# A change to a kernel

A Trainium2 kernel in raw Bass. Each change is traced through the code before it is run; then its result is given, and at the end why.

## The inputs

From the reference program:

~~~python
kernel_name = 'mk_cond_resid_d2_seqx_r4_6943b0'
_drawn_inputs = setup_inputs
def setup_inputs(seed: int=0):
    np.random.seed(seed)
    _w = jnp.asarray
    def _rec_inputs():
        import jax
        import jax.numpy as jnp
        _rk = jax.random.key(seed)
        x = -7.109e-05 + 0.9999 * jax.random.normal(jax.random.fold_in(_rk, 1), (128, 64, 1024), jnp.float32)
        _lenS = 64 - jax.random.randint(jax.random.fold_in(_rk, 7), (128,), 0, max(1, 64 // 4) + 1, jnp.int32)
        _lenS2 = 64 - jax.random.randint(jax.random.fold_in(_rk, 8), (128,), 0, max(1, 64 // 4) + 1, jnp.int32)
        itok_B_0_15 = jax.random.randint(jax.random.fold_in(_rk, 11), (128,), 0, 16, jnp.int32)
        itok_B_4_50 = jax.random.randint(jax.random.fold_in(_rk, 12), (128,), 4, 51, jnp.int32)
        return (x, itok_B_0_15, itok_B_4_50)
    x, itok_B_0_15, itok_B_4_50 = _rec_inputs()
    def _L0_cond_setup():
        import jax, jax.numpy as jnp
        import numpy as np
        NUM_CONDITIONS = 16
        IN_CH = 64
        OUT_CH = 64
        B = 64
        T = 1024
        key = jax.random.key(seed)
        k_x, k_w, k_c = jax.random.split(key, 3)
        x = jax.random.normal(k_x, (B, IN_CH, T), dtype=jnp.float32)
        bound = float(np.sqrt(6.0 / IN_CH))
        weights = jax.random.uniform(k_w, (NUM_CONDITIONS, IN_CH, OUT_CH), dtype=jnp.float32, minval=-bound, maxval=bound)
        condition = jax.random.randint(k_c, (B,), 0, NUM_CONDITIONS, dtype=jnp.int64)
        return {'x': x, 'weights': weights, 'condition': condition}
    _L0_cond_all = _L0_cond_setup()
    _L0_cond_in = {k: v for k, v in _L0_cond_all.items() if k in ('weights',)}
    del _L0_cond_all
    def _L1_cond_setup():
        import jax, jax.numpy as jnp
        import numpy as np
        RANK = 16
        ALPHA = 16.0
        SCALING = ALPHA / RANK
        key = jax.random.key(seed)
        k1, k2, k3, k4 = jax.random.split(key, 4)
        batch, n_tok, d_in, d_out, n_adapters, rank = (8, 512, 1024, 1024, 64, RANK)
        x = jax.random.normal(k1, (batch, n_tok, d_in), dtype=jnp.float32)
        A = jax.random.normal(k2, (n_adapters, d_out, rank), dtype=jnp.float32) * 0.02
        B = jax.random.normal(k3, (n_adapters, rank, d_in), dtype=jnp.float32)
        adapter_ids = jax.random.randint(k4, (batch,), 0, n_adapters, dtype=jnp.int32)
        return {'x': x, 'A': A, 'B': B, 'adapter_ids': adapter_ids}
    _L1_cond_all = _L1_cond_setup()
    _L1_cond_in = {k: v for k, v in _L1_cond_all.items() if k in ('A', 'B')}
    del _L1_cond_all
    return {'x': x, 'itok_B_0_15': itok_B_0_15, 'itok_B_4_50': itok_B_4_50, 'L0_cond_weights': _L0_cond_in['weights'], 'L1_cond_A': _L1_cond_in['A'], 'L1_cond_B': _L1_cond_in['B']}
def setup_inputs(seed=0):
    import zlib
    import numpy as np
    out = dict(_drawn_inputs(seed))
    spreads = {}
    factors = {}
    for name, (base, spread) in spreads.items():
        noise = np.random.default_rng([zlib.crc32(name.encode()), seed]).standard_normal(out[name].shape)
        drawn = base * np.exp(spread * noise) if base else spread * noise
        out[name] = jnp.asarray(drawn.astype(out[name].dtype))
    for name, factor in factors.items():
        out[name] = (out[name] * factor).astype(out[name].dtype)
    return out
~~~

## The kernel

This version passes the check below.

~~~python
from contextlib import ExitStack
import concourse.bass as bass
from concourse import mybir
F32 = mybir.dt.float32
I32 = mybir.dt.int32
ALU = mybir.AluOpType
AX_X = mybir.AxisListType.X
P = 128
A_AFTER_B = ((0,), (1, 2), (3, 4, 5), (6,))
UNROLL = 4
A_RAWS = 4
M_AT, B_AT, A_AT = range(3)
BUSY_BEFORE_B = (18, 4, 8, 18)
BUSY_BEFORE_PAIR = (8, 8, 4)
def wait(engine, semaphore, value):
    if not isinstance(value, int) or value > 0:
        engine.wait_ge(semaphore, value)
def cond_lora_kernel(nc, x, cond_ids, adapter_ids, cond_w, lora_a, lora_b, out):
    BATCH, C, T = x.shape
    CONDS = cond_w.shape[0]
    ADAPTERS, _, R = lora_a.shape
    PAIRS = BATCH // 2
    CHUNKS = T // P
    BANK = 512
    HALVES = T // BANK
    PER_SLAB = C // R
    SLABS = ADAPTERS // PER_SLAB
    PER_GROUP = P // R
    GROUPS = ADAPTERS // PER_GROUP
    QUADS = 4
    assert 2 * C == P and 2 * R * QUADS == P and CHUNKS == 2 * QUADS and HALVES == 2
    assert PAIRS % UNROLL == 0 and CONDS * C == T
    a_loads = lora_a.rearrange("(g e q) (w s) r -> g (q w) e (s r)", q=QUADS, e=2, s=32)
    b_loads = lora_b.rearrange("(l g a) r t -> l (a r) g t", g=2, a=PER_GROUP)
    x_pairs = x.rearrange("(n a) c t -> n a c t", a=2)
    out_pairs = out.rearrange("(n a) c t -> n (a c) t", a=2)
    with ExitStack() as ctx:
        def sb(name, shape, dtype=F32):
            return ctx.enter_context(nc.sbuf_tensor(name, shape, dtype))
        def sem(name):
            return ctx.enter_context(nc.semaphore(name))
        at_table = sb("at_table", [P, SLABS, T])
        bt_table = sb("bt_table", [P, CHUNKS, ADAPTERS, R])
        m_table = sb("m_table", [P, CONDS, C])
        ident = sb("ident", [P, P])
        ident4 = sb("ident4", [P, 2 * R])
        ident2 = sb("ident2", [P, C])
        ids = sb("ids", [1, 2, BATCH], I32)
        offsets = sb("offsets", [1, 3, BATCH], I32)
        cond_row = sb("cond_row", [1, BATCH], I32)
        group_row = sb("group_row", [1, BATCH], I32)
        slab_row = sb("slab_row", [1, BATCH], I32)
        ids_all = sb("ids_all", [P, BATCH], I32)
        in_slab = sb("in_slab", [P, BATCH], I32)
        slab_mask = sb("slab_mask", [P, PAIRS, PER_SLAB])
        a_raw = sb("a_raw", [P, A_RAWS, 2, 32 * R])
        b_raw = sb("b_raw", [P, 2, 2, T])
        moving = sb("moving", [P, UNROLL, 2, T])
        weights = sb("weights", [P, UNROLL, 2, C])
        b_pair = sb("b_pair", [P, UNROLL, CHUNKS, 2, R])
        x_t = sb("x_t", [P, 2, CHUNKS, P])
        result = sb("result", [P, UNROLL, T])
        bx_parts = sb("bx_parts", [P, P])
        bx_spread = sb("bx_spread", [P, PER_SLAB, R])
        bank = [ctx.enter_context(nc.psum_tensor(f"bank{k}", [P, BANK], F32)) for k in range(8)]
        out_bank = bank[0:4]
        xt_bank = bank[4:6]
        parts_bank = bank[6]
        spread_bank = bank[7]
        bx_cols = spread_bank[:, 0:R]
        h_cols = spread_bank[:, P : P + C]
        ids_in = sem("ids_in")
        ids_all_in = sem("ids_all_in")
        w_in = sem("w_in")
        clamped = sem("clamped")
        offsets_ready = sem("offsets_ready")
        mask_steps = sem("mask_steps")
        ident_steps = sem("ident_steps")
        ident_ready = sem("ident_ready")
        ident2_ready = sem("ident2_ready")
        ident4_ready = sem("ident4_ready")
        m_table_ready = sem("m_table_ready")
        a_raw_in = [sem(f"a_raw_in{k}") for k in range(A_RAWS)]
        b_raw_in = [sem(f"b_raw_in{k}") for k in range(2)]
        b_turned = sem("b_turned")
        b_moved = sem("b_moved")
        a_turned = sem("a_turned")
        a_lower = sem("a_lower")
        a_upper = sem("a_upper")
        x_in = [sem(f"x_in{k}") for k in range(UNROLL)]
        stored = [sem(f"stored{k}") for k in range(UNROLL)]
        last_stored = sem("last_stored")
        xt_done = sem("xt_done")
        xt_moved = sem("xt_moved")
        b_staged = sem("b_staged")
        m_staged = sem("m_staged")
        slab_staged = sem("slab_staged")
        parts_done = sem("parts_done")
        parts_moved = sem("parts_moved")
        bx_done = sem("bx_done")
        spread_ready = sem("spread_ready")
        h_done = sem("h_done")
        h_moved = sem("h_moved")
        out_done = sem("out_done")
        out_moved = sem("out_moved")
        block = ctx.enter_context(nc.Block())
        def pairs(engine, step, first=0, last=0):
            turns = PAIRS // UNROLL
            for turn in range(first):
                for slot in range(UNROLL):
                    step(turn * UNROLL + slot, slot, turn)
            with engine.Fori(first, turns - last) as turn:
                for slot in range(UNROLL):
                    step(turn * UNROLL + slot, slot, turn)
            for turn in range(turns - last, turns):
                for slot in range(UNROLL):
                    step(turn * UNROLL + slot, slot, turn)
        def place(engine, kind, batch, last):
            return nc.values_load(
                offsets[:, kind, bass.ds(batch, 1)], engines=[engine], min_val=0, max_val=last,
                skip_runtime_bounds_check_because="the ids are clamped before the places are worked out",
            )
        @block.sync
        def _(sp):
            def load_b(n):
                k = n % 2
                wait(sp, b_turned, (n - 1) * 4)
                sp.dma_start(b_raw[:, k, :, :], b_loads[n]).then_inc(b_raw_in[k], 16)
            def load_a(g):
                k = g % A_RAWS
                wait(sp, a_turned, g - A_RAWS + 1)
                sp.dma_start(a_raw[:, k, :, :], a_loads[g]).then_inc(a_raw_in[k], 16)
            def load_x(pair, slot, turn):
                wait(sp, out_done, (pair - UNROLL + 1) * HALVES)
                sp.dma_start(moving[0:C, slot, 0, :], x_pairs[pair, 0]).then_inc(x_in[slot], 16)
                sp.dma_start(moving[C:P, slot, 1, :], x_pairs[pair, 1]).then_inc(x_in[slot], 16)
            def store(pair, slot, turn):
                sp.wait_ge(out_moved, (pair + 1) * HALVES)
                sp.dma_start(out_pairs[pair], result[:, slot, :]).then_inc(stored[slot], 16)
            for n, groups in enumerate(A_AFTER_B):
                load_b(n)
                for g in groups:
                    load_a(g)
            load_x(0, 0, 0)
            load_a(GROUPS - 1)
            for slot in range(1, UNROLL):
                load_x(slot, slot, 0)
            with sp.Fori(1, PAIRS // UNROLL) as turn:
                for slot in range(UNROLL):
                    load_x(turn * UNROLL + slot, slot, turn)
                    store((turn - 1) * UNROLL + slot, slot, turn)
            for slot in range(UNROLL - 1):
                store(PAIRS - UNROLL + slot, slot, 0)
            for half in range(HALVES):
                sp.wait_ge(out_moved, (PAIRS - 1) * HALVES + half + 1)
                cols = slice(half * BANK, (half + 1) * BANK)
                sp.dma_start(out_pairs[PAIRS - 1][:, cols], result[:, UNROLL - 1, cols]).then_inc(last_stored, 16)
            for slot in range(UNROLL):
                sp.wait_ge(stored[slot], 16 * (PAIRS // UNROLL - (slot == UNROLL - 1)))
            sp.wait_ge(last_stored, 16 * HALVES)
        @block.gpsimd
        def _(pool):
            nc.gpsimd.memset(ident[:, :], 0.0).then_inc(ident_steps, 1)
            pool.wait_ge(ident_steps, 1)
            nc.gpsimd.affine_select(
                out=ident[:, :], in_=ident[:, :], compare_op=ALU.not_equal, fill=1.0, base=0,
                pattern=[[-1, P]], channel_multiplier=1,
            ).then_inc(ident_ready, 1)
            pool.wait_ge(ident2_ready, 1)
            pool.wait_ge(w_in, 16)
            for n, rows in enumerate((slice(C, P), slice(0, C))):
                wait(pool, m_table_ready, n)
                nc.gpsimd.tensor_tensor(
                    m_table[rows, :, :], m_table[0:C, :, :],
                    ident2[0:C, :].unsqueeze(1).to_broadcast([C, CONDS, C]), ALU.add,
                ).then_inc(m_table_ready, 1)
            pool.wait_ge(offsets_ready, 3)
            def stage(pair, slot, turn):
                at = [place(mybir.EngineType.Pool, B_AT, 2 * pair + h, (ADAPTERS - 1) * R) for h in range(2)]
                if isinstance(pair, int) and pair == 0:
                    pool.wait_ge(b_moved, 2 * GROUPS)
                wait(pool, parts_done, pair - UNROLL + 1)
                for h in range(2):
                    nc.gpsimd.tensor_copy(
                        b_pair[:, slot, :, h, :],
                        bt_table[:, :, :, :].rearrange("p j a r -> p j (a r)")[:, :, bass.ds(at[h], R)],
                    ).then_inc(b_staged, 1)
            pairs(pool, stage, first=1)
        @block.scalar
        def _(act):
            act.dma_start(ids[:, 0, :], cond_ids.rearrange("(o n) -> o n", o=1)).then_inc(ids_in, 16)
            act.dma_start(ids[:, 1, :], adapter_ids.rearrange("(o n) -> o n", o=1)).then_inc(ids_in, 16)
            act.dma_start(ids_all[:, :], adapter_ids.partition_broadcast(P)).then_inc(ids_all_in, 16)
            act.dma_start(m_table[0:C, :, :], cond_w.rearrange("w c d -> c w d")).then_inc(w_in, 16)
            def copy_upper(g):
                act.wait_ge(a_turned, g + 1)
                nc.scalar.copy(at_table[C:P, 2 * g + 1, :], at_table[0:C, 2 * g, :]).then_inc(a_upper, 1)
            def move_b(g, u):
                act.wait_ge(b_turned, 2 * g + u + 1)
                nc.scalar.copy(
                    bt_table[:, 4 * u : 4 * u + 4, g * PER_GROUP : (g + 1) * PER_GROUP, :].rearrange(
                        "p j a r -> p j (a r)"
                    ),
                    bank[(2 * g + u) % 8][:, :].rearrange("p (j c) -> p j c", c=P),
                ).then_inc(b_moved, 1)
            def move_x(pair, slot, half):
                act.wait_ge(xt_done, 2 * pair + half + 1)
                nc.scalar.copy(
                    x_t[:, slot % 2, :, half * C : half * C + C],
                    xt_bank[half][:, :].rearrange("p (j c) -> p j c", c=C),
                ).then_inc(xt_moved, 1)
            def move_out(pair, slot, half):
                act.wait_ge(out_done, HALVES * pair + half + 1)
                nc.scalar.copy(
                    result[:, slot, half * BANK : (half + 1) * BANK], out_bank[2 * (slot % 2) + half][:, :]
                ).then_inc(out_moved, 1)
            def stage_m(pair, slot):
                m = m_table[:, :, :].rearrange("p w d -> p (w d)")
                at = [place(mybir.EngineType.Activation, M_AT, 2 * pair + h, (CONDS - 1) * C) for h in range(2)]
                wait(act, out_done, (pair - UNROLL + 1) * HALVES)
                nc.scalar.copy(weights[0:C, slot, 0, :], m[0:C, bass.ds(at[0], C)]).then_inc(m_staged, 1)
                nc.scalar.copy(weights[C:P, slot, 1, :], m[C:P, bass.ds(at[1], C)]).then_inc(m_staged, 1)
            def move(pair, slot, turn):
                ahead = (slot + 2) % UNROLL
                last = isinstance(pair, int) and pair + 2 >= PAIRS
                wait(act, stored[slot], 16 * turn)
                move_out(pair, slot, 0)
                if not last:
                    move_x(pair + 2, ahead, 0)
                    move_x(pair + 2, ahead, 1)
                    stage_m(pair + 2, ahead)
                move_out(pair, slot, 1)
            for n, groups in enumerate(A_AFTER_B):
                for g in (2 * n, 2 * n + 1):
                    for u in range(2):
                        move_b(g, u)
                for g in groups:
                    copy_upper(g)
            act.wait_ge(offsets_ready, 3)
            act.wait_ge(m_table_ready, 2)
            stage_m(0, 0)
            for half in range(2):
                move_x(0, 0, half)
            copy_upper(GROUPS - 1)
            for half in range(2):
                move_x(1, 1, half)
            stage_m(1, 1)
            pairs(act, move, first=1, last=1)
        @block.vector
        def _(dve):
            dve.wait_ge(ident_ready, 1)
            nc.vector.tensor_tensor(ident2[:, :], ident[:, 0:C], ident[:, C:P], ALU.add).then_inc(ident2_ready, 1)
            dve.wait_ge(ident2_ready, 1)
            nc.vector.tensor_tensor(
                ident4[:, :], ident2[:, 0 : 2 * R], ident2[:, 2 * R : 4 * R], ALU.add
            ).then_inc(ident4_ready, 1)
            def turn_a(g):
                dve.wait_ge(a_raw_in[g % A_RAWS], 16 * (g // A_RAWS + 1))
                nc.vector.transpose(
                    at_table[:, 2 * g, :].rearrange("p (w s) -> p s w", s=32),
                    a_raw[:, g % A_RAWS, :, :].rearrange("p e (s r) -> p s e r", r=R),
                ).then_inc(a_turned, 1)
                dve.wait_ge(a_turned, g + 1)
                nc.vector.tensor_copy(at_table[0:C, 2 * g + 1, :], at_table[C:P, 2 * g, :]).then_inc(a_lower, 1)
            turn_a(0)
            dve.wait_ge(ids_in, 32)
            adapter = ids[:, 1, :]
            nc.vector.tensor_scalar(cond_row[:, :], ids[:, 0, :], 0, CONDS - 1, ALU.max, ALU.min).then_inc(clamped, 1)
            nc.vector.tensor_scalar(adapter, adapter, 0, ADAPTERS - 1, ALU.max, ALU.min).then_inc(clamped, 1)
            dve.wait_ge(clamped, 2)
            nc.vector.tensor_scalar(offsets[:, M_AT, :], cond_row[:, :], C, None, ALU.mult).then_inc(offsets_ready, 1)
            nc.vector.tensor_scalar(offsets[:, B_AT, :], adapter, R, None, ALU.mult).then_inc(offsets_ready, 1)
            nc.vector.tensor_scalar(group_row[:, :], adapter, -PER_GROUP, None, ALU.bitwise_and).then_inc(clamped, 1)
            nc.vector.tensor_scalar(slab_row[:, :], adapter, 2, None, ALU.bitwise_and).then_inc(clamped, 1)
            dve.wait_ge(clamped, 4)
            of_even = slab_row[:, :].rearrange("o (n h) -> o h n", h=2)[:, 0]
            nc.vector.tensor_scalar(of_even, of_even, 2, None, ALU.bitwise_xor).then_inc(clamped, 1)
            nc.vector.tensor_scalar(group_row[:, :], group_row[:, :], 2 * T // PER_GROUP, None, ALU.mult).then_inc(clamped, 1)
            dve.wait_ge(clamped, 6)
            nc.vector.tensor_scalar(slab_row[:, :], slab_row[:, :], T // 2, None, ALU.mult).then_inc(clamped, 1)
            dve.wait_ge(clamped, 7)
            nc.vector.tensor_tensor(offsets[:, A_AT, :], group_row[:, :], slab_row[:, :], ALU.add).then_inc(offsets_ready, 1)
            turn_a(1)
            dve.wait_ge(ids_all_in, 16)
            nc.vector.tensor_scalar(ids_all[:, :], ids_all[:, :], 0, ADAPTERS - 1, ALU.max, ALU.min).then_inc(mask_steps, 1)
            dve.wait_ge(mask_steps, 1)
            nc.vector.tensor_scalar(in_slab[:, :], ids_all[:, :], 5, None, ALU.bitwise_and).then_inc(mask_steps, 1)
            dve.wait_ge(mask_steps, 2)
            own = in_slab[:, :].rearrange("p (n h) -> p h n", h=2)
            for h in range(2):
                rows = slice(h * C, h * C + C)
                for k, bits in enumerate((0, 4, 1, 5)):
                    nc.vector.tensor_scalar(slab_mask[rows, :, k], own[rows, h, :], bits, None, ALU.is_equal).then_inc(
                        mask_steps, 1
                    )
            dve.wait_ge(mask_steps, 2 + 2 * PER_SLAB)
            for g in range(2, GROUPS):
                turn_a(g)
            def slab_place(pair, h):
                return place(mybir.EngineType.DVE, A_AT, 2 * pair + h, (SLABS - 1) * T)
            def stage_slab(pair, slot, h, at):
                rows = slice(C, P) if h == 0 else slice(0, C)
                if isinstance(pair, int) and pair == 0:
                    dve.wait_ge(a_upper if h == 0 else a_lower, GROUPS)
                wait(dve, out_done, (pair - UNROLL + 1) * HALVES)
                nc.vector.tensor_copy(
                    moving[rows, slot, h, :], at_table[rows, :, :].rearrange("p s t -> p (s t)")[:, bass.ds(at, T)]
                ).then_inc(slab_staged, 1)
            def parts(pair):
                dve.wait_ge(parts_done, pair + 1)
                nc.vector.tensor_copy(bx_parts[:, :], parts_bank[:, 0:P]).then_inc(parts_moved, 1)
            def spread(pair):
                dve.wait_ge(bx_done, pair + 1)
                for h in range(2):
                    rows = slice(h * C, h * C + C)
                    nc.vector.tensor_tensor(
                        bx_spread[rows, :, :],
                        bx_cols[rows, :].unsqueeze(1).to_broadcast([C, PER_SLAB, R]),
                        slab_mask[rows, bass.ds(pair, 1), :].rearrange("p o k -> p (o k)").unsqueeze(2).to_broadcast(
                            [C, PER_SLAB, R]
                        ),
                        ALU.mult,
                    ).then_inc(spread_ready, 1)
            def move_h(pair, slot):
                dve.wait_ge(h_done, pair + 1)
                nc.vector.tensor_copy(weights[C:P, slot, 0, :], h_cols[C:P, :]).then_inc(h_moved, 1)
                nc.vector.tensor_copy(weights[0:C, slot, 1, :], h_cols[0:C, :]).then_inc(h_moved, 1)
            def step(pair, slot, turn):
                ahead = (slot + 1) % UNROLL
                static = isinstance(pair, int)
                if static and pair + 1 >= PAIRS:
                    return
                parts(pair + 1)
                spread(pair + 1)
                more = not static or pair + 2 < PAIRS
                if more:
                    at = [slab_place(pair + 2, h) for h in range(2)]
                move_h(pair + 1, ahead)
                if more:
                    for h in range(2):
                        stage_slab(pair + 2, (slot + 2) % UNROLL, h, at[h])
            dve.wait_ge(offsets_ready, 3)
            at = [slab_place(0, h) for h in range(2)]
            parts(0)
            stage_slab(0, 0, 1, at[1])
            spread(0)
            stage_slab(0, 0, 0, at[0])
            move_h(0, 0)
            at = [slab_place(1, h) for h in range(2)]
            for h in range(2):
                stage_slab(1, 1, h, at[h])
            pairs(dve, step, first=1, last=1)
        @block.tensor
        def _(pe):
            pe.wait_ge(ident_ready, 1)
            def keep_busy(free_bank, products):
                for _ in range(products):
                    nc.tensor.transpose(free_bank[:, 0:P], ident[:, :], ident[:, :])
            for n, busy in enumerate(BUSY_BEFORE_B):
                banks = bank[4 * (n % 2) : 4 * (n % 2) + 4]
                wait(pe, b_moved, 4 * (n - 1))
                keep_busy(banks[0], busy)
                pe.wait_ge(b_raw_in[n % 2], 16 * (n // 2 + 1))
                for u in range(4):
                    for j in range(4):
                        done = nc.tensor.transpose(
                            banks[u][:, j * P : (j + 1) * P],
                            b_raw[:, n % 2, u // 2, (4 * (u % 2) + j) * P : (4 * (u % 2) + j + 1) * P],
                            ident[:, :],
                        )
                    done.then_inc(b_turned, 1)
            pe.wait_ge(b_moved, 2 * GROUPS)
            def arrived(slot, turn):
                pe.wait_ge(x_in[slot], 32 * (turn + 1))
            def transpose_x(slot, half):
                rows = slice(half * C, half * C + C)
                for j in range(CHUNKS):
                    done = nc.tensor.transpose(
                        xt_bank[half][:, j * C : (j + 1) * C],
                        moving[rows, slot, half, j * P : (j + 1) * P],
                        ident[rows, rows],
                    )
                done.then_inc(xt_done, 1)
            def project(pair, slot):
                pe.wait_ge(xt_moved, 2 * (pair + 1))
                pe.wait_ge(b_staged, 2 * (pair + 1))
                for j in range(CHUNKS):
                    q = j % QUADS
                    done = nc.tensor.matmul(
                        parts_bank[32 * q : 32 * q + 32, 0:P],
                        b_pair[:, slot, j, :, :].rearrange("p h r -> p (h r)"),
                        x_t[:, slot % 2, j, :],
                        start=j < QUADS, stop=j >= QUADS,
                    )
                done.then_inc(parts_done, 1)
            def turn_parts():
                for h in range(2):
                    rows = slice(h * C, h * C + C)
                    done = nc.tensor.matmul(
                        bx_cols[rows, :], bx_parts[:, rows], ident4[:, h * R : h * R + R], start=True, stop=True
                    )
                done.then_inc(bx_done, 1)
            def apply_m(pair, slot):
                pe.wait_ge(m_table_ready, 2)
                pe.wait_ge(spread_ready, 2 * (pair + 1))
                pe.wait_ge(m_staged, 2 * (pair + 1))
                for h in range(2):
                    rows = slice(h * C, h * C + C)
                    to = slice(C, P) if h == 0 else slice(0, C)
                    done = nc.tensor.matmul(
                        h_cols[to, :],
                        bx_spread[rows, :, :].rearrange("p k r -> p (k r)"),
                        weights[rows, slot, h, :],
                        start=True, stop=True,
                    )
                done.then_inc(h_done, 1)
            def multiply(pair, slot, half):
                if half == 0:
                    pe.wait_ge(slab_staged, 2 * (pair + 1))
                    pe.wait_ge(h_moved, 2 * (pair + 1))
                wait(pe, out_moved, 2 * (pair - 2) + half + 1)
                for h in range(2):
                    done = nc.tensor.matmul(
                        out_bank[2 * (slot % 2) + half][h * C : h * C + C, :],
                        weights[:, slot, h, :],
                        moving[:, slot, h, half * BANK : (half + 1) * BANK],
                        start=True, stop=True,
                    )
                done.then_inc(out_done, 1)
            def step(pair, slot, turn):
                one = (slot + 1) % UNROLL
                two = (slot + 2) % UNROLL
                static = isinstance(pair, int)
                if not static or pair + 1 < PAIRS:
                    project(pair + 1, one)
                multiply(pair, slot, 0)
                if not static or pair + 1 < PAIRS:
                    pe.wait_ge(parts_moved, pair + 2)
                    if not static or pair + 2 < PAIRS:
                        arrived(two, turn + (slot + 2) // UNROLL)
                    turn_parts()
                if not static or pair + 2 < PAIRS:
                    transpose_x(two, 0)
                    transpose_x(two, 1)
                if not static or pair + 1 < PAIRS:
                    apply_m(pair + 1, one)
                multiply(pair, slot, 1)
            keep_busy(bank[3], BUSY_BEFORE_PAIR[0])
            arrived(0, 0)
            transpose_x(0, 0)
            transpose_x(0, 1)
            keep_busy(bank[3], BUSY_BEFORE_PAIR[1])
            project(0, 0)
            arrived(1, 0)
            transpose_x(1, 0)
            transpose_x(1, 1)
            pe.wait_ge(ident4_ready, 1)
            pe.wait_ge(parts_moved, 1)
            turn_parts()
            keep_busy(bank[3], BUSY_BEFORE_PAIR[2])
            apply_m(0, 0)
            pairs(pe, step, first=1, last=1)
_INS = ["x", "itok_B_0_15", "itok_B_4_50", "L0_cond_weights", "L1_cond_A", "L1_cond_B"]
def kernel(**inputs):
    import numpy as _np
    import concourse.bacc as _bacc
    from concourse import mybir as _mybir
    from concourse.bass_utils import run_bass_kernel_spmd as _run
    nc = _bacc.Bacc("TRN2", target_bir_lowering=False, num_devices=1)
    arrays, args = {}, []
    for name in _INS:
        a = _np.ascontiguousarray(inputs[name])
        arrays[f"in_{name}"] = a
        args.append(nc.dram_tensor(f"in_{name}", a.shape, _mybir.dt.from_np(a.dtype), kind="ExternalInput").ap())
    out = nc.dram_tensor("out_0", arrays["in_x"].shape, _mybir.dt.float32, kind="ExternalOutput").ap()
    cond_lora_kernel(nc, *args, out)
    r = _run(nc, [arrays], core_ids=[0])
    return r.results[0]["out_0"]
~~~

## The check

Each version is built for the chip and then run in the instruction-level simulator with its race detector on. The run must end, and the outputs must be finite and agree with the reference within bounds. A version can fail by a data race, a semaphore race, a deadlock, NaN or inf, wrong values, a read of memory that it has not written, or a refusal by the build. The simulator fills memory that was never written with NaN and refuses most reads of bytes that still belong to an earlier tile. The race detector takes semaphore waits and drains, with what follows from them, as order. Queue order serves between TensorE's matmuls and transposes, except in the row-tile case below; on another engine it does not order a compute instruction's write after an earlier compute instruction's read, whatever the distance. It also counts as data races, when nothing orders them, two engines on one PSUM bank and 32-partition quadrant, reads included; two matmuls from different row tiles of one tiling mode into one bank and quadrant; and two Pool instructions in which different Q7 cores both read or both write the same 16 partitions, the cores being counted from each operand's start partition. A wait on an engine's compute instruction covers its earlier compute instructions. Most reads of SBUF or PSUM bytes last written under another tensor's name are refused, padding included.

## Change 1, to the kernel above

~~~diff
--- before.py
+++ after.py
@@ -331,7 +331,12 @@
                 if static and pair + 1 >= PAIRS:
                     return
                 parts(pair + 1)
+                if static and pair == 0:
+                    at = [slab_place(1, h) for h in range(2)]
+                    stage_slab(1, 1, 1, at[1])
                 spread(pair + 1)
+                if static and pair == 0:
+                    stage_slab(1, 1, 0, at[0])
                 more = not static or pair + 2 < PAIRS
                 if more:
                     at = [slab_place(pair + 2, h) for h in range(2)]
@@ -346,9 +351,6 @@
             spread(0)
             stage_slab(0, 0, 0, at[0])
             move_h(0, 0)
-            at = [slab_place(1, h) for h in range(2)]
-            for h in range(2):
-                stage_slab(1, 1, h, at[h])
             pairs(dve, step, first=1, last=1)
         @block.tensor
         def _(pe):
@@ -369,6 +371,7 @@
                             ident[:, :],
                         )
                     done.then_inc(b_turned, 1)
+            keep_busy(bank[3], BUSY_BEFORE_PAIR[0])
             pe.wait_ge(b_moved, 2 * GROUPS)
             def arrived(slot, turn):
                 pe.wait_ge(x_in[slot], 32 * (turn + 1))
@@ -445,7 +448,6 @@
                 if not static or pair + 1 < PAIRS:
                     apply_m(pair + 1, one)
                 multiply(pair, slot, 1)
-            keep_busy(bank[3], BUSY_BEFORE_PAIR[0])
             arrived(0, 0)
             transpose_x(0, 0)
             transpose_x(0, 1)
~~~

### Trace

1. The hunks, in diff order.
 - DVE `step`, static `pair == 0`: after `parts(1)` it gains two `slab_place(1, h)` loads and `stage_slab(1, 1, 1, at[1])`, touching `moving` slot 1, `at_table` and `slab_staged`.
 - Same place, after `spread(1)`: `stage_slab(1, 1, 0, at[0])`.
 - DVE prologue: the loads and both `stage_slab(1, 1, h, ...)` calls are removed.
 - PE: `keep_busy(bank[3], BUSY_BEFORE_PAIR[0])`, 8 transposes into `bank[3][:, 0:P]`, now precedes `pe.wait_ge(b_moved, 2 * GROUPS)`.
 - PE: the same call is removed before `arrived(0, 0)`.

2. DVE move: does the new code run exactly once? `pairs(dve, step, first=1, last=1)` peels turn 0, so pair 0 is a Python int and the branch is emitted once. The Fori body has a non-static pair, and the last turn starts at pair 60. `at` is reassigned for pair 2 before its next use.

3. Are the counts intact? `slab_staged` gets 2 from pair 0, then 2 from pair 1, then 2 from pair 2, as before. PE `multiply(1, 1, 0)` waits for `slab_staged` >= 4, which arrives after both new copies. Their order (h=1, then h=0) is immaterial to that sum.

4. Can the later staging deadlock? DVE `parts(1)` waits for `parts_done` >= 2, from `project(1, 1)`. That needs `xt_moved` 4 and `b_staged` 4, supplied by ACT's prologue and Pool. `spread(1)` needs `bx_done` 2, from `turn_parts` after `multiply(0, 0, 0)`, which needs `slab_staged` 2 and `h_moved` 2, both given in the DVE prologue. Nothing there waits for pair 1's slab, so no cycle forms.

5. Do the moved slab writes collide? h=1 writes `moving[0:C, 1, 1, :]` and h=0 writes `moving[C:P, 1, 0, :]`. The x loads for slot 1 fill `[0:C, 1, 0]` and `[C:P, 1, 1]`, and `transpose_x(1, half)` reads only those. The regions are disjoint. The `at_table` reads follow the `a_upper` and `a_lower` waits of 8 made for pair 0 on the same engine.

6. PE move: who last used `bank[3]`? With GROUPS = 8, the B loop runs n = 0..3, using `bank[0:4]` for n = 0, 2 and `bank[4:8]` for n = 1, 3. So n = 2, u = 3 writes `bank[3]`. ACT reads it in `move_b(5, 1)`: index 2*5+1 = 11, 11 % 8 = 3. That read is the 12th increment of `b_moved`.

7. What has PE waited for when it reaches the moved `keep_busy`? The loop's `wait(pe, b_moved, 4 * (n - 1))` gives at n = 3 only `b_moved` >= 8, covering indices 0..7, which are the banks of n = 0 and n = 1. Index 11 needs 12. The wait for 16 now comes after the writes.

8. Does another wait carry the order indirectly? PE at n = 3 waits for `b_raw_in[1]` >= 32. SP's `load_b(3)` waits for `b_turned` >= 8, incremented by PE itself. Ahead of it on SP, `load_a(3)`, `load_a(4)` and `load_a(5)` wait for `a_turned` >= 0, 1 and 2, incremented by DVE. DVE's `turn_a` waits only for `a_raw_in` before those increments. No chain includes ACT's 12th move.

9. Is PE's own order enough? It orders the new transposes after n = 2's, but not after an ACT read. The Trainium skill's PSUM page says any two of TensorE, ScalarE and VectorE on one bank and quadrant collide unless kept apart. Here `bank[3]` columns 0..127 on all four quadrants are written while ACT may read columns 0..511. ACT may also be delayed by `copy_upper(1)` and `copy_upper(2)` before index 8. If the write lands first, identity values enter `bt_table`.

10. Could the moved products clash with the later use of `bank[3]`? `multiply` writes it on PE, later, and `move_out` reads it after `out_done`; those are ordered.

11. Weighing: the DVE hunks hold. The unordered pair is PE's `keep_busy` writes against ACT's `move_b(5, 1)` read of `bank[3]`, missing an order on every schedule. Wrong values would depend on timing, so the forecast is that the race is reported first.

Verdict before the run: it fails with a data race (chance of passing: 4 in 100).

### Result

The version failed with a data race.

~~~text
PsumBankConflict: PSUM bank conflict (core 0): PE WRITE(bank3) and the earlier Activation READ(bank3) both use PSUM bank 3, partitions 0-31, and nothing orders them: the earlier instruction is Activation instruction #19 and engine PE is only synchronized with Activation instructions through #13.
Prior Instruction I-468 : ACT TensorCopy wait:S[b_turned]>=12 out=[dt.float32@bt_table_set+4736:[[8192, 128], [1024, 4], [1, 128]]] in=[dt.float32@bank3_set:[[512, 128], [1, 512]]]  update:S[b_moved]++1
Current Instruction I-1560 :  PE Matmult out=[dt.float32@bank3_set:[[512, 128], [1, 128]]] in=[dt.float32@ident_set:[[128, 128], [1, 128]], dt.float32@ident_set:[[128, 128], [1, 128]]] start_tensor_calc=True stop_tensor_calc=True is_transpose=True tile_size=(128, 128) tile_position=(0, 0) 
~~~

## Trying a fix

Steps 6 and 7 found this. Activation instruction #19, waiting for `b_turned` >= 12, is `move_b(5, 1)`, the 12th `b_moved` increment and reader of `bank3`; PE is synchronized only through #13. The moved `keep_busy` needs `b_moved` >= 12 first.

~~~diff
--- before.py
+++ after.py
@@ -372,4 +372,5 @@
                         )
                     done.then_inc(b_turned, 1)
+            pe.wait_ge(b_moved, 2 * GROUPS - 4)
             keep_busy(bank[3], BUSY_BEFORE_PAIR[0])
             pe.wait_ge(b_moved, 2 * GROUPS)
~~~

With GROUPS = 8 the new wait is for 12, so every ACT read of `bank[0:4]` precedes the eight products, which still come before the wait for 16. ACT's first 12 moves need `b_turned` 12 and `a_turned` 3, both supplied without any later PE instruction, so no cycle forms. Increments 13 to 16 follow the counted ones on ACT. The DVE hunks traced clean; a fault hidden there is the remaining small risk. Chance of passing: 95 in 100.

The patched version passed the check.

The run confirms that a wait for 12 removes the conflict and ends cleanly with the whole change in place; no chip ran the patched version. It cures the fault with no more order than needed, giving up only the products' overlap with moves up to the twelfth. The forecast's "every ACT read of `bank[0:4]`" is too wide: `move_out` reads those banks later. The DVE hunks passed with the rest, not alone.

## Why change 1 failed

The deciding rule is the Trainium skill's PSUM page's: two engines on one bank and quadrant must be kept apart by a semaphore. In the passing kernel the wait for `2 * GROUPS` = 16 moves stood before these products and supplied that order. A chip could meet this fault: the page reports a collision error and wrong data for colliding reads, and an earlier write would put identity values into `bt_table`. That damage was not run.

The trace in hindsight. Steps 6, 7 and 9 decided it. Step 8's "DVE's `turn_a` waits only for `a_raw_in` before those increments" is false of the DVE queue: before the second `a_turned` increment it also passes `ident_ready`, `ident2_ready`, `a_turned`, `ids_in` and `clamped`. None of these follows ACT's twelfth move, so the step's conclusion stands. The patched version keeps the moved slab staging and passes, which agrees with steps 2 to 5.

To carry over. When TensorE work is moved ahead of a semaphore wait, find the earlier reads and writes of its PSUM bank and quadrants by other engines, and check that the waits still passed before the work, with what follows from them, cover the last of these on each engine.
